# A change to a kernel

A Trainium2 kernel in raw Bass. Each change is traced through the code before it is run; then its result is given, and at the end why.

## The inputs

From the reference program:

~~~python
kernel_name = 'mk_decoder_preln_d2_seqx_r8_2ca469'
~~~

The reference program's inputs, by name, type and shape:

~~~text
x: float32 [8, 256, 256]
ctx_2048: float32 [8, 64, 256]
mask_BxSx4224_bf0: bool [8, 256, 528]
L0_attn_wq: float32 [256, 256]
L0_attn_bq: float32 [256]
L0_attn_wk: float32 [256, 256]
L0_attn_bk: float32 [256]
L0_attn_wv: float32 [256, 256]
L0_attn_bv: float32 [256]
L0_attn_wo: float32 [256, 256]
L0_attn_bo: float32 [256]
L0_xattn_wq: float32 [256, 256]
L0_xattn_wk: float32 [256, 256]
L0_xattn_wv: float32 [256, 256]
L0_xattn_wo: float32 [256, 256]
L0_ffn_router_weight: float32 [8, 256]
L0_ffn_w_in: float32 [8, 1024, 256]
L0_ffn_w_out: float32 [8, 256, 512]
L0_ffn_bias: float32 [256]
L1_attn_Wq: float32 [16, 256, 16]
L1_attn_bq: float32 [16, 16]
L1_attn_Wk: float32 [4, 256, 16]
L1_attn_bk: float32 [4, 16]
L1_attn_Wv: float32 [4, 256, 16]
L1_attn_bv: float32 [4, 16]
L1_xattn_Wq: float32 [256, 256]
L1_xattn_bq: float32 [256]
L1_xattn_Wkv: float32 [256, 512]
L1_xattn_bkv: float32 [512]
L1_xattn_Wp: float32 [256, 256]
L1_xattn_bp: float32 [256]
L1_ffn_w_router: float32 [256, 16]
L1_ffn_we1: float32 [16, 256, 128]
L1_ffn_we3: float32 [16, 256, 128]
L1_ffn_we2: float32 [16, 128, 256]
L1_ffn_ws1: float32 [256, 512]
L1_ffn_ws3: float32 [256, 512]
L1_ffn_ws2: float32 [512, 256]
~~~

## The kernel

This version passes the check below. Parts that the changes do not touch are left out, as marked.

~~~python
from contextlib import ExitStack
import numpy as np
import concourse.bass as bass
from concourse import mybir
F32 = mybir.dt.float32
BF = mybir.dt.bfloat16
I32 = mybir.dt.int32
ALU = mybir.AluOpType
ACT = mybir.ActivationFunctionType
AX = mybir.AxisListType.X
MAGIC = 12582912.0
BIG = 3.0e38
LN255 = float(np.log(255.0))
B, S, D, H, T = 8, 256, 256, 16, 16
class Signals:
# ... lines 16 to 20 left out
    def up(self, kind, *ix, by=1):
        if kind not in self.sem:
            self.sem[kind] = self.ctx.enter_context(self.nc.semaphore("s_" + kind))
        n = self.count.get(kind, 0) + by
        self.count[kind] = n
        if self.building:
            assert self.value[(kind, *ix)] == n, (kind, ix)
        else:
            assert (kind, *ix) not in self.value, (kind, ix)
            self.value[(kind, *ix)] = n
        return self.sem[kind], by
    def landing(self, kind, *ix):
        return self.up(kind, *ix, by=16)
    def at(self, kind, *ix):
        if any(type(i) is int and i < 0 for i in ix):
            return None
        if not self.building:
            return None
        return kind, self.value[(kind, *ix)]
class Queue:
    def __init__(self, e, sig, own):
        self.e, self.sig, self.seen, self.own, self.n = e, sig, {}, own, 0
    def wait_ge(self, *events):
        for ev in events:
            if ev is None:
                continue
            kind, v = ev
            if self.seen.get(kind, 0) < v:
                self.seen[kind] = v
                self.e.wait_ge(self.sig.sem[kind], v)
    def step(self):
        self.n += 1
        return self.sig.up(self.own, self.n)
    def chain(self):
        return self.sig.at(self.own, self.n) if self.n else None
class Tally:
# ... lines 57 to 60 left out
    iota = dma_start = indirect_dma_start = then_inc = wait_ge = same
# ... lines 62 to 65 left out
        self.sig, self.of = sig, {}
# ... lines 67 to 69 left out
    def take(self, ring, key, until):
        n = self.turn.get(ring, 0)
        self.turn[ring] = n + 1
        b = ring[n % len(ring)]
        before, self.until[b] = self.until[b], until
        self.of[key] = b
        return b, [self.sig.at(*k) for k in before]
def bc(ap, dim, n):
    shape = list(ap.shape)
    ix = tuple(slice(None) for _ in range(dim)) + (None,)
    return ap[ix].to_broadcast(shape[:dim] + [n] + shape[dim:])
# ... lines 81 to 93 left out
def decoder(nc, I, out):
    with ExitStack() as ctx:
        sig = Signals(nc, ctx)
        up, landing, at = sig.up, sig.landing, sig.at
        banks = Banks(sig)
        def sb(name, shape, dt=F32):
            return ctx.enter_context(nc.sbuf_tensor(name, shape, dt))
        PS = [ctx.enter_context(nc.psum_tensor(f"ps{i}", [128, 512], F32)) for i in range(8)]
# ... lines 102 to 104 left out
        xn = sb("xn", [128, 2, D])
        st = sb("st", [128, T, 6])
# ... lines 107 to 112 left out
        slotc = sb("slotc", [128, 1])
# ... lines 114 to 117 left out
        aux = sb("aux", [128, 1024])
        W = sb("W", [128, 24576])
        ctxT = sb("ctxT", [128, 2, 512])
        ctxNw = sb("ctxN", [128, 8 * D])
        ctxV, ctxQ = ctxNw[:, 0:1024].rearrange("p (c d) -> p c d", c=4), halves(ctxNw[:, 1024:2048])
# ... lines 123 to 131 stand in the diff
        b_v = [small(256), W[:, 19235:19299]]
        w_o0, b_o0 = halves(small(512)), small(256)
# ... lines 134 to 136 left out
        we13, we2 = halves(W[:, 0:8192]), W[:, 8192:12288]
        ws13, ws2 = halves(W[:, 12288:14336]), W[:, 14336:15360].rearrange("p (c n) -> p c n", c=4)
        w_r1 = halves(W[:, 15360:15392])
        o = 15392
# ... lines 141 to 147 stand in the diff
        sv = ctxNw[:, 1536:1540]
        def rows_of(name):
# ... lines 150 to 158 left out
        def x_ready(s, t):
            return [at("x" if t < 2 else "x1" if t < 8 else "x2", 0) if s == 0 else None,
                    at("x_a0", t) if s == 1 else None, at("x_c0", t) if s == 2 else None,
                    at("x_e", 0, t, 1) if s == 3 else None, at("x_a1", t) if s == 4 else None,
                    at("x_c1", t) if s == 5 else None]
# ... lines 164 to 170 stand in the diff
            q.wait_ge(*x_ready(s, t))
            e.bn_stats(st[:, t, :], x[:, t, :]).then_inc(*q.step())
            q.wait_ge(q.chain())
            e.bn_aggr(mv[:, t, :], st[:, t, :]).then_inc(*q.step())
# ... lines 175 to 179 left out
        def ln_norm1(q, s, t, base=()):
# ... lines 181 to 183 left out
            q.wait_ge(at("rstd", s, t), at("ve", s, t), *base)
            q.e.tensor_scalar(normed(s, t), x[:, t, :], mv[:, t, 0:1], rstd[:, t:t + 1],
                              ALU.subtract, ALU.mult).then_inc(*up("xn", s, t))
# ... lines 187 to 192 left out
        def ln_norm(q, s, p, base=()):
# ... lines 194 to 212 left out
        def router_mms(q, L, p, ring):
            NE, w = (8, w_r0) if L == 0 else (16, w_r1)
# ... lines 215 to 219 left out
        def router_copy(q, L, p):
            NE = 8 if L == 0 else 16
            q.wait_ge(at("lg", L, p), *ends(1 if L == 0 else 4))
            q.e.copy(Lg[L][:, 2 * p:2 * p + 2, :], PS[banks.of["lg", L, p]][:, 0:2 * NE].rearrange("p (j e) -> p j e", j=2)).then_inc(
                *up("lgs", L, p))
        def ends(s):
            if s == 0:
                return []
            if s == 1:
                return [at("x_a0", T - 1), at("f1t", 0, B - 1, 1), at("ps2", 0, B - 1, 3, 2), at("pv", 0, B - 1, 3),
                        at("consts", "all")]
            if s == 2:
                return [at("x_c0", T - 1), *ends(1)]
            if s == 3:
                return [at("down", 0, 38), at("u_t", 0, 38), at("up", 0, 38), at("x_t", 0, 38), at("x_b0", T - 1)] + y_stored(0)
# ... lines 235 to 243 stand in the diff
                    g.pop(0)
                n -= 1
        class Attention:
# ... lines 247 to 276 left out
                self.DQ = nc.dram_tensor(f"q_parts{L}", (2, 3, 128, 512), BF, kind="Internal").ap()
                self.DK = nc.dram_tensor(f"k_parts{L}", (2, 3, self.KR, 512 if L == 0 else 256), BF, kind="Internal").ap()
# ... lines 279 to 615 left out
            def sp_stack(self, q, b):
# ... lines 617 to 623 left out
                def rows(D, c, n):
# ... lines 625 to 683 left out
        class Cross0:
# ... lines 685 to 816 left out
            def gpsimd(self, q):
                self.pool_front(q, 0)
                for b in range(B):
# ... lines 820 to 825 left out
                    if b > 1:
                        steps([experts[0].pool_scatter(q, b - 2)], 99)
# ... lines 828 to 834 stand in the diff
                self.NX, self.NY = (3, 2) if L == 0 else (4, 4)
                wr = Work(work, *((4640, 5476) if L == 0 else (8460, 9700)))
                wk = Work(work, 0, 4640 if L == 0 else 8460)
                def te(w, n=NE, dt=F32):
                    return w(T * n, dt).rearrange("p (t e) -> p t e", e=n)
# ... lines 840 to 843 left out
                self.idx = te(wr, K).bitcast(I32)
                self.G, self.Ib = te(wk), te(wk)
                self.s1 = wk(2 * T).rearrange("p (a t) -> p a t", a=2)
                if L == 0:
# ... lines 848 to 871 stand in the diff
                self.rsh, self.rso = (1, 2, 3, 4), (5, 6, 7)
                self.row_max = NE * RS
                self.ln = 2 if L == 0 else 5
                self.base = lambda: ends(2 if L == 0 else 5)
                self.w_in = lambda: [at("w_m0", "d")] if L == 0 else [at("w_m1", "1")]
            def pe_slots(self, q):
                L, NT, NC, HD = self.L, self.NT, self.NC, self.HD
                regs = {}
                for i in range(NT + 3):
                    if i < NT:
                        s = i
                        bk, free = banks.take(self.ra, ("x_t", L, s), [("xT", L, s)])
                        q.wait_ge(at(f"ld{s % self.NX}", L, s), *free)
                        for k in range(2):
                            mm = q.e.transpose(PS[bk][:, 128 * k:128 * k + 128], self.XB[s % self.NX][:, 128 * k:128 * k + 128], idf[:, :])
                        mm.then_inc(*up("x_t", L, s))
                    if 1 <= i <= NT:
# ... lines 889 to 891 left out
                        bks = []
                        for c in range(n):
# ... lines 894 to 900 stand in the diff
                                mm = q.e.matmul(PS[bks[c]][:, 0:N], self.XT[s % 2][:, k, :],
                                                w[:, k, bass.ds(regs[s] + 512 * c if c else regs[s], N)],
# ... lines 903 to 911 left out
                    if i >= 3:
# ... lines 913 to 920 left out
                        mm.then_inc(*up("down", L, s))
            def y_by(self, s):
                return "y_d" if self.L == 1 or s % 2 else "y_a"
            def pe_rank(self, q, p, ring):
                L, NE = self.L, self.NE
                b, free = banks.take(ring, ("rank", L, p), [("rank_d", L, p)])
                q.wait_ge(at("sel", L, p), at("consts", "all"), *free)
                q.e.matmul(PS[b][:, 0:2 * NE], upb[:, :], self.selb[:, 2 * p:2 * p + 2, :].rearrange("p t e -> p (t e)"),
                           start=True, stop=False, skip_group_check=True)
                q.e.matmul(PS[b][:, 0:2 * NE], oneb[:, :], self.cb[:, 2 * p:2 * p + 2, :].rearrange("p t e -> p (t e)"),
# ... lines 931 to 954 stand in the diff
                for i in range(4):
                    bk, free = banks.take(self.rso, ("sh_o", 4 * blk + i), [("x_s", 4 * blk + i)])
                    q.wait_ge(at("sh_m", blk, 3), *free)
                    mm = pair_mms(q, PS[bk][:, 0:256], [(self.sU[c][:, 128 * i:128 * i + 128], ws2[:, c, :]) for c in range(4)])
                    mm.then_inc(*up("sh_o", 4 * blk + i))
# ... lines 960 to 967 stand in the diff
                        steps([self.pe_shared(q, blk)], 99)
            def dve_rank_init(self, q):
                L, e = self.L, q.e
                q.wait_ge(*ends(1 if L == 0 else 4))
                for i in range(self.NE):
                    e.memset(self.base1[:, i:i + 1], float(RS * i + 1)).then_inc(*q.step())
                e.memset(self.cb[:, 0, :], 0.0).then_inc(*q.step())
                e.memset(self.rep, BIG).then_inc(*up("rep", L))
            def dve_rank_a(self, q, p):
                L, e, K, Sel, v8, rep, lg = self.L, q.e, self.K, self.Sel, self.v8, self.rep, Lg[self.L]
                ts = slice(2 * p, 2 * p + 2)
# ... lines 979 to 982 left out
                e.tensor_copy(rep[:, ts, 0:K], v8[:, ts, 0:K]).then_inc(*q.step())
# ... lines 984 to 989 left out
                e.tensor_tensor(Sel[:, ts, :], Sel[:, ts, :], lg[:, ts, :], ALU.not_equal).then_inc(*q.step())
                q.wait_ge(q.chain())
                e.tensor_copy(self.selb[:, ts, :], Sel[:, ts, :]).then_inc(*q.step())
# ... lines 993 to 997 left out
            def dve_rank_b(self, q, p):
                L, e, Ia, w8 = self.L, q.e, self.Ia, self.w8
                ts = slice(2 * p, 2 * p + 2)
                q.wait_ge(at("rank", L, p))
                e.tensor_tensor(Ia[:, ts, :], PS[banks.of["rank", L, p]][:, 0:2 * self.NE].rearrange("p (t e) -> p t e", t=2),
                                bc(self.base1, 1, 2), ALU.add).then_inc(*up("rank_d", L, p))
                yield
                q.wait_ge(at("rank_d", L, p))
                e.tensor_tensor(Ia[:, ts, :], Ia[:, ts, :], self.Sel[:, ts, :], ALU.mult).then_inc(*q.step())
                yield
                q.wait_ge(q.chain())
                for t in (2 * p, 2 * p + 1):
# ... lines 1010 to 1016 stand in the diff
                def do(inst):
                    inst.then_inc(*q.step())
# ... lines 1019 to 1033 stand in the diff
                while s < NE:
                    e.tensor_tensor(ot[:, s:NE], cu[:, s:NE], cu[:, 0:NE - s], ALU.add).then_inc(*q.step())
                    do(e.tensor_copy(ot[:, 0:s], cu[:, 0:s]))
                    cu, ot = ot, cu
# ... lines 1038 to 1040 left out
                e.tensor_tensor(self.shift, self.shift, self.base1, ALU.subtract).then_inc(*q.step())
                cv, col = self.cmp, self.col
                do(e.tensor_scalar(cv, cu, slotc[:, :], None, ALU.is_le))
                do(e.tensor_reduce(col[:, 0:1], cv, AX, ALU.add))
                e.tensor_scalar(col[:, 0:1], col[:, 0:1], NE - 1.0, 1024.0 if L == 0 else 256.0, ALU.min, ALU.mult).then_inc(*q.step())
                do(e.tensor_scalar(ce, ce, -128.0, float(RS), ALU.mult, ALU.add))
# ... lines 1047 to 1055 stand in the diff
                e.tensor_tensor(lg, lg, v8[:, :, 0:1].to_broadcast([128, T, NE]), ALU.subtract).then_inc(*up("lg_d", L))
                yield
                yield
                q.wait_ge(at("lg_e", L))
                e.tensor_tensor(G, lg, Sel, ALU.mult).then_inc(*q.step())
                yield
                q.wait_ge(q.chain())
                e.tensor_reduce(self.s1[:, 0, :], G, AX, ALU.add).then_inc(*q.step())
                yield
                q.wait_ge(q.chain())
                e.reciprocal(self.s1[:, 1, :], self.s1[:, 0, :]).then_inc(*q.step())
                yield
                q.wait_ge(q.chain())
                e.scalar_tensor_tensor(out=G, in0=G, scalar=1.0 if L == 0 else 0.8, in1=bc(self.s1[:, 1, :], 2, NE),
                                       op0=ALU.mult, op1=ALU.mult).then_inc(*q.step())
                yield
                for j in range(K):
                    q.wait_ge(q.chain())
                    e.tensor_tensor(Ib, Ia, w8[:, :, j:j + 1].to_broadcast([128, T, NE]), ALU.is_equal).then_inc(*q.step())
                    yield
                    q.wait_ge(q.chain())
                    e.tensor_tensor(Ib, Ib, G, ALU.mult).then_inc(*q.step())
                    yield
# ... lines 1079 to 1084 stand in the diff
                q.wait_ge(q.chain())
                e.tensor_tensor(Ib, Ib, Sel, ALU.mult).then_inc(*q.step())
                yield
                q.wait_ge(q.chain())
                for t in range(T):
                    e.max(w8[:, t, :], Ib[:, t, :]).then_inc(*q.step())
                    if t % 4 == 3:
                        yield
                q.wait_ge(q.chain())
                e.tensor_scalar(self.idy, w8[:, :, 0:K], -1.0, None, ALU.add).then_inc(*up("idy", L))
            def dve_slots(self, q):
# ... lines 1096 to 1101 stand in the diff
                        src = PS[banks.of["up", L, s, 1]][:, 0:HD] if L == 0 else PS[banks.of["up", L, s, 0]][:, HD:2 * HD]
                        q.wait_ge(at("silu", L, s))
                        q.e.tensor_tensor(self.Ub[s % 2], self.Ub[s % 2], src, ALU.mult).then_inc(*up("u", L, s))
                    if 2 <= i <= NT + 1:
                        s = i - 2
                        q.wait_ge(at("u_t", L, s), at("down", L, s - 2), *self.base())
                        q.e.tensor_copy(self.UT[s % 2], PS[banks.of["u_t", L, s]][:, 0:HD]).then_inc(*up("uT", L, s))
                    if i >= 3:
                        self.y_copy(q, i - 3, "y_d", q.e.tensor_copy)
# ... lines 1111 to 1117 stand in the diff
                    q.wait_ge(at("sh_s", blk, c), at("sh_b", blk, c), at("sh_o", 4 * blk - 1), *self.base())
                    q.e.tensor_tensor(self.sU[c], self.sS[c % 2], PS[banks.of["sh_b", blk, c]][:, :], ALU.mult).then_inc(*up("sh_m", blk, c))
                    yield
                for i in range(4):
                    t = 4 * blk + i
                    q.wait_ge(at("sh_o", t), at("xn", 5, t))
                    q.e.scalar_tensor_tensor(out=x[:, t, :], in0=PS[banks.of["sh_o", t]][:, 0:256], scalar=0.2, in1=x[:, t, :],
                                             op0=ALU.mult, op1=ALU.add).then_inc(*up("x_s", t))
# ... lines 1126 to 1140 stand in the diff
                        beside = [self.dve_shared(q, blk)]
                        steps(beside, 4)
                        for t in range(4 * blk - 4, 4 * blk):
                            self.add(q, t)
                            steps(beside, 1)
                    for t in range(12, 16):
# ... lines 1147 to 1156 stand in the diff
                        q.e.activation(Lg[L], Lg[L], ACT.Exp).then_inc(*up("lg_e", L))
                    if i < NT:
                        s = i
                        q.wait_ge(at("x_t", L, s), at("up", L, s - 2), *self.base())
                        q.e.copy(self.XT[s % 2], halves(PS[banks.of["x_t", L, s]][:, 0:256])).then_inc(*up("xT", L, s))
                    if 1 <= i <= NT:
                        s = i - 1
                        q.wait_ge(at("up", L, s), at("u_t", L, s - 2), *self.base())
# ... lines 1165 to 1170 left out
            def act_shared(self, q, blk):
                for c in range(4):
                    q.wait_ge(at("sh_a", blk, c), at("sh_m", blk, c - 2) if c > 1 else at("sh_m", blk - 1, c + 2), *self.base())
                    q.e.activation(self.sS[c % 2], PS[banks.of["sh_a", blk, c]][:, :], ACT.Silu).then_inc(*up("sh_s", blk, c))
                    yield
            def pool_scatter(self, q, p):
                L, K = self.L, self.K
# ... lines 1178 to 1189 stand in the diff
                    q.e.memset(kM, 0.0).then_inc(*up("kM0"))
                    for t in range(T):
# ... lines 1192 to 1226 stand in the diff
        vT, vq = halves(kvw(1024)), halves(kvw(512, BF))
        def kv_base():
            return ends(3)
# ... lines 1230 to 1341 left out
        class Cross1:
# ... lines 1343 to 1385 left out
            def pe_pv(self, q, t, hp):
                n = 8 * t + hp
                if hp == 0:
                    _, free = banks.take(self.bO, ("c1_pv", t), [("c1_On", t)])
# ... lines 1390 to 1436 left out
            def dve_queries(self, q, t):
# ... lines 1438 to 1446 left out
                e.tensor_scalar(s4, am, 1.0 / 127.0, 4e-8, ALU.mult, ALU.max).then_inc(*q.step())
                yield
                q.wait_ge(q.chain(), at("c1_exp", t - 2, H - 1))
                e.tensor_scalar(self.sq[t % 2], s4, 0.25, None, ALU.mult).then_inc(*q.step())
                e.tensor_scalar(self.nsq[t % 2], s4, -0.25, None, ALU.mult).then_inc(*up("c1_sq", t))
# ... lines 1452 to 1454 left out
                e.tensor_tensor(q3, q3, bc(rq, 2, 16), ALU.mult).then_inc(*q.step())
                yield
                q.wait_ge(q.chain())
                e.tensor_scalar(qf, qf, MAGIC, MAGIC, ALU.add, ALU.subtract).then_inc(*up("c1_qr", t))
            def dve_max(self, q, t, h):
                q.wait_ge(at("c1_s", t, h), at("c1_nb", t - 1, h), *ends(4))
                q.e.tensor_reduce(self.mm[:, h:h + 1], PS[banks.of["c1_s", t, h]][:, :], AX, ALU.max).then_inc(*up("c1_mx", t, h))
            def dve_round(self, q, n):
                q.wait_ge(at("c1_exp", *self.unit(2 * n + 1)), at("c1_at", n - 2))
                q.e.tensor_scalar(self.ei[n % 2], self.ee[n % 3], MAGIC, MAGIC, ALU.add, ALU.subtract).then_inc(*up("c1_ei", n))
            def dve_on(self, q, t):
                q.wait_ge(at("c1_rs", t), at("c1_pv", 8 * t + 7), at("c1_ot", t - 1))
                q.e.tensor_tensor(heads(self.On, 16), heads(PS[7][:, 0:256], 16), bc(self.rs, 2, 16), ALU.mult).then_inc(*up("c1_On", t))
            def vector(self, q):
# ... lines 1469 to 1474 stand in the diff
                experts[1].dve_rank_init(q)
                queries, rank = [self.dve_queries(q, 0)], []
                steps(queries, 99)
                for i, (t, h) in enumerate(self.rounds):
# ... lines 1479 to 1535 left out
            def pool_Q3(self, q, t):
                q.wait_ge(at("c1_qr", t), at("c1_z"), at("c1_qt", t - 1))
                q.e.tensor_scalar(self.Q3[:, :, 0:48].rearrange("p h (c d) -> p h c d", d=16), bc(heads(self.qf, 16), 2, 3), 127.0, -127.0,
                                  ALU.min, ALU.max).then_inc(*up("c1_Q3", t))
            def pool_nb(self, q, t, h):
                q.wait_ge(at("c1_mx", t, h), at("c1_sq", t), at("c1_exp", t - 1, h))
                q.e.tensor_scalar(self.nb[:, h:h + 1], self.mm[:, h:h + 1], self.nsq[t % 2][:, h:h + 1], LN255, ALU.mult, ALU.add).then_inc(
# ... lines 1543 to 1548 stand in the diff
                        self.pool_nb(q, *self.unit(i - 1))
                    if h in (6, 7) and self.ln5(t) is not None:
                        ln_pow1(q, 5, 2 * self.ln5(t) + h - 6)
                    if h == 10 and t + 1 < T:
                        self.pool_Q3(q, t + 1)
                    if h == 11 and t < T:
                        q.wait_ge(at("x_a1", t), at("w_cr1", "bp"), at("xn", 4, t))
                        q.e.tensor_tensor(x[:, t, :], x[:, t, :], bp1, ALU.add).then_inc(*up("c1_xb", t))
                    if h in (12, 13) and self.ln4(t):
                        ln_pow1(q, 4, 2 * self.ln4(t) + h - 12)
                    if h == 13 and self.ln5(t - 1) is not None:
# ... lines 1560 to 1566 stand in the diff
        def tensor_program(q):
            attention[0].tensor(q)
            cross0.tensor(q)
# ... lines 1570 to 1573 left out
        def vector_program(q):
# ... lines 1575 to 1577 left out
            e.tensor_copy(idf[:, :], W[:, 0:128]).then_inc(*q.step())
            e.tensor_copy(idb[:, :], W[:, 0:128]).then_inc(*q.step())
            e.tensor_copy(maskQ[:, :], W[:, 128:256]).then_inc(*q.step())
            e.tensor_copy(maskK[:, :], W[:, 256:384]).then_inc(*q.step())
            e.tensor_copy(upb[:, :], W[:, 384:512]).then_inc(*q.step())
            e.memset(oneb[:, :], 1.0).then_inc(*q.step())
            e.memset(zt256, 0.0).then_inc(*up("consts", "z256"))
            q.wait_ge(at("iota"))
            e.tensor_copy(slotc[:, :], sloti).then_inc(*up("consts", "all"))
# ... lines 1587 to 1607 left out
        def sync_program(q):
            e = q.e
            xd, od = I["x"].rearrange("(t p) d -> p t d", p=128), out.rearrange("(t p) d -> p t d", p=128)
            def late(dst, src, *name):
                return lambda: e.dma_start(dst, src).then_inc(*landing(*name))
            e.dma_start(x[:, 0:2, :], xd[:, 0:2, :]).then_inc(*landing("x", 0))
            e.dma_start(W[:, 0:512], I["c_sq"]).then_inc(*landing("c", "sq"))
            e.dma_start(w_att[0], rows_of("w_att0")).then_inc(*landing("w_att", 0))
            e.dma_start(b_qk[0], I["b_qk0"]).then_inc(*landing("w_att", "qk"))
            e.dma_start(b_v[0], spread("b_v0")).then_inc(*landing("w_att", "b"))
            attention[0].sp_rows(q)
            e.dma_start(x[:, 2:8, :], xd[:, 2:8, :]).then_inc(*landing("x1", 0))
# ... lines 1620 to 1622 left out
            attention[0].sync(q, [
                [late(x[:, 8:16, :], xd[:, 8:16, :], "x2", 0)],
                [late(w_o0, rows_of("w_o0"), "w_o0", "w"), late(b_o0, spread("b_o0"), "w_o0", "b"),
# ... lines 1626 to 1632 stand in the diff
            e.dma_start(wout0.rearrange("p (c n) -> p c n", c=32), I["w_out0"].rearrange("(c p) n -> p c n", p=128)).then_inc(*landing("w_m0", "d"))
            experts[0].sync(q)
            q.wait_ge(at("down", 0, 38))
            e.dma_start(w_att[1], rows_of("w_att1")).then_inc(*landing("w_at1", "w"))
            e.dma_start(b_qk[1], I["b_qk1"]).then_inc(*landing("w_at1", "qk"))
            e.dma_start(b_v[1], spread("b_v1")).then_inc(*landing("w_at1", "b"))
            attention[1].sp_rows(q)
            e.dma_start(wq1, rows_of("w_q1")).then_inc(*landing("w_cr1", "q"))
            e.dma_start(wkv, rows_of("w_kv1")).then_inc(*landing("w_cr1", "kv"))
            e.dma_start(wp1, rows_of("w_p1")).then_inc(*landing("w_cr1", "p"))
            e.dma_start(bq1, spread("b_q1")).then_inc(*landing("w_cr1", "bq"))
            e.dma_start(bkv, spread("b_kv1")).then_inc(*landing("w_cr1", "bkv"))
            e.dma_start(bp1, spread("b_p1")).then_inc(*landing("w_cr1", "bp"))
            attention[1].sync(q, [[], [],
                [late(ws13, rows_of("ws13"), "w_m1", "s")],
                [late(ws2, I["ws2"].rearrange("(c p) n -> p c n", p=128), "w_m1", "t")],
                [late(w_r1, rows_of("w_r1"), "w_m1r", "r")],
# ... lines 1650 to 1659 stand in the diff
            program(Queue(Tally(), sig, name))
        sig.build()
# ... lines 1662 to 1669 left out
def constants():
# ... lines 1671 to 1678 left out
        for _ in range(3):
# ... lines 1680 to 1687 left out
    rows = np.ones((15, H, S), np.float32)
# ... lines 1689 to 1726 left out
def kernel(**inputs):
# ... lines 1728 to 1731 left out
    I = {k: nc.dram_tensor(f"in_{k}", v.shape, mybir.dt.from_np(v.dtype), kind="ExternalInput").ap()
# ... lines 1733 to 1737 left out
~~~

## The check

Each version is built for the chip and then run in the instruction-level simulator with its race detector on. The run must end, and the outputs must be finite and agree with the reference within bounds. A version can fail by a data race, a semaphore race, a deadlock, NaN or inf, wrong values, a read of memory that it has not written, or a refusal by the build. The simulator fills memory that was never written with NaN and refuses most reads of bytes that still belong to an earlier tile.

## Change 1, to the kernel above

~~~diff
--- before.py
+++ after.py
@@ -123,9 +123,11 @@
         work = sb("work", [128, 9700])
         SM = sb("SM", [128, 5392])
         RS = 2048 + 128
-        NROW = 16 * RS + 128
-        XS = nc.dram_tensor("xs_scratch", (NROW, D), F32, kind="Internal").ap()
-        YS = nc.dram_tensor("ys_scratch", (79 * 128, D), F32, kind="Internal").ap()
+        XW = D + 8
+        XS = [nc.dram_tensor("xs_scratch0", (8 * RS + 128, D), F32, kind="Internal").ap(),
+              nc.dram_tensor("xs_scratch1", (16 * RS + 128, XW), F32, kind="Internal").ap()]
+        YS = [nc.dram_tensor("ys_scratch0", (39 * 128, D), F32, kind="Internal").ap(),
+              nc.dram_tensor("ys_scratch1", (512 + 4 * S * B, D), F32, kind="Internal").ap()]
         small = Work(SM, 0, 5136)
         w_att = [halves(small(1536)), halves(W[:, 18464:19232])]
         b_qk = [small(4), W[:, 19232:19235]]
@@ -141,7 +143,10 @@
         wq1, wkv, wp1 = halves(W[:, o:o + 512]), halves(W[:, o + 512:o + 1536]), halves(W[:, o + 1536:o + 2048])
         bq1, bkv, bp1 = W[:, o + 2048:o + 2304], W[:, o + 2304:o + 2816], W[:, o + 2816:o + 3072]
         zt256, sloti = SM[:, 5136:5392], work[:, 9364:9365].bitcast(I32)
-        xall = [work[:, 5604:9700].rearrange("p (t n) -> p t n", t=T), W[:, 19616:23712].rearrange("p (t n) -> p t n", t=T)]
+        xall = [work[:, 5604:9700].rearrange("p (t n) -> p t n", t=T), W[:, 19616:19616 + T * XW].rearrange("p (t n) -> p t n", t=T)]
+        zt1 = W[:, 19616 + T * XW:19616 + (T + 1) * XW]
+        yt = [W[:, 19616 + 4 * D * i:19616 + 4 * D * i + 4 * D] for i in range(4)]
+        ext_i, seq_i, seq = aux[:, 0:64].bitcast(I32), aux[:, 64:144].bitcast(I32), aux[:, 144:224]
         Lg = [work[:, 5476:5604].rearrange("p (t n) -> p t n", t=T), ctxNw[:, 1608:1864].rearrange("p (t n) -> p t n", t=T)]
         kM = SM[:, 0:4096].bitcast(BF).rearrange("p (h n) -> p h n", h=H)
         Vq = ctxNw[:, 1024:1536].bitcast(BF).rearrange("p (c n) -> p c n", c=4)
@@ -164,7 +169,7 @@
         def xnT_read(s, p):
             return [None, at("vv", 0, p), at("c0_s", p, 1), at("lg", 0, p), at("vv", 1, p), at("c1_q", 2 * p + 1)][s]
         def normed(s, t):
-            return xall[0 if s == 2 else 1][:, t, :] if s in (2, 5) else xn[:, t % 2, :]
+            return xall[0 if s == 2 else 1][:, t, 0:D] if s in (2, 5) else xn[:, t % 2, :]
         ln_before = {}
         def ln_stat(q, s, t):
             e = q.e
@@ -235,9 +240,10 @@
             if s == 4:
                 return [at("x_a1", T - 1), at("f1t", 1, B - 1, 1), at("ps2", 1, B - 1, 3, 2), at("pv", 1, B - 1, 3)]
             return [at("x_c1", T - 1), at("c1_s", T - 1, H - 1), at("c1_ot", T - 1), at("c1_o", T - 1)]
+        stored = ("st", "su")
         def y_stored(L):
             NT, NY = ((39, 2), (79, 4))[L]
-            return [at(f"st{i}", L, (NT - 1 - i) // NY * NY + i) for i in range(NY)]
+            return [at(f"{stored[L]}{i}", (NT - 1 - i) // NY * NY + i) for i in range(NY)]
         def steps(g, n=1):
             while n and g:
                 if next(g[0], "end") == "end":
@@ -828,7 +834,7 @@
                 steps([experts[0].pool_scatter(q, B - 2)], 99)
         class Experts:
             def __init__(self, L):
-                self.L = L
+                self.L, self.rows_out = L, []
                 self.NE, self.K, self.NT, self.NC = (8, 2, 39, 4) if L == 0 else (16, 4, 79, 1)
                 NE, K, NT = self.NE, self.K, self.NT
                 self.HD = HD = 128 * self.NC
@@ -848,24 +854,27 @@
                     self.gk = ctxNw[:, 1544:1576].rearrange("p (t e) -> p t e", e=K)
                     self.idy = ctxNw[:, 1576:1608].rearrange("p (t e) -> p t e", e=K).bitcast(I32)
                 else:
-                    self.gk, self.idy = te(wk, K), te(wk, K).bitcast(I32)
+                    self.gk = te(wk, K)
                 self.ce, self.cf, self.endt, self.shift = [wk(NE) for _ in range(4)]
                 self.col, self.offrow = wk(2), wk(256)[0:1, :].bitcast(I32)
                 self.tails = wk(NE)[0:1, :].bitcast(I32)
                 self.offs, self.rows = self.offrow[:, 0:128], self.offrow[:, 128:256]
-                self.XB = [wk(256) for _ in range(self.NX)]
+                self.XB = [wk(256 if L == 0 else XW) for _ in range(self.NX)]
                 self.XT = [halves(wk(256)) for _ in range(2)]
                 self.cmp = wk(NE)
                 if L == 0:
                     self.YG = [SM[:, 4096 + 256 * i:4352 + 256 * i] for i in range(4)] + [ctxNw[:, 256 * i:256 * i + 256] for i in range(4)]
                 else:
-                    self.YG = [xall[1][:, i, :] for i in range(16)]
+                    self.YG = [yt[i // 4][:, 256 * (i % 4):256 * (i % 4) + 256] for i in range(16)]
                 self.Ub = [wk(HD) for _ in range(2)]
                 self.UT = [wk(HD) for _ in range(2)]
                 self.YB = [wk(256) for _ in range(self.NY)]
                 if L == 1:
                     self.sU = [wk(512) for _ in range(4)]
                     self.sS = [wk(512) for _ in range(2)]
+                    self.El, self.own = aux[:, 224:232].rearrange("p (t e) -> p t e", t=2), aux[:, 232:312]
+                    self.cmpt = wk(NT * NE).rearrange("p (t e) -> p t e", e=NE)
+                    self.dm, self.dst = [wk(5) for _ in range(self.NY)], [wk(1).bitcast(I32) for _ in range(self.NY)]
                 self.rl = (0, 1)
                 self.rh = (1, 2, 3, 4) if L == 0 else (1, 2, 3)
                 self.ra, self.rt, self.ro = (0,), (5,), (6, 7)
@@ -894,7 +903,7 @@
                             bk, free = banks.take(self.rh, ("up", L, s, c), [("u", L, s)])
                             q.wait_ge(*free)
                             bks.append(bk)
-                        q.wait_ge(at("xT", L, s), at("offs", L), *self.w_in())
+                        q.wait_ge(at("xT", L, s), at("plan", L, "offs"), *self.w_in())
                         regs[s] = q.e.value_load(self.offs[0:1, s:s + 1], min_val=0, max_val=7168 if L == 0 else 3840)
                         for c in range(n):
                             for k in range(2):
@@ -931,24 +940,31 @@
                            start=False, stop=True, skip_group_check=True).then_inc(*up("rank", L, p))
             def pe_route(self, q):
                 L, NE = self.L, self.NE
+                shared = [self.pe_shared(q, 0)] if L == 1 else []
+                steps(shared, 4)
                 ln_turn(q, self.ln, B - 1, self.rl)
+                steps(shared)
                 router_mms(q, L, B - 1, self.rl)
+                steps(shared, 2)
                 self.pe_rank(q, B - 1, self.rl)
-                b, free = banks.take(self.rl, ("tot", L), [("tot_d", L)])
+                b, free = banks.take(self.rl, ("tot", L), [("plan", L, "tot_d")])
                 q.wait_ge(*free)
                 q.e.matmul(PS[b][:, 0:NE], oneb[:, :], self.cb[:, T, :], start=True, stop=True).then_inc(*up("tot", L))
-                b, free = banks.take(self.rl, ("row", L), [("offs", L)])
-                q.wait_ge(at("col", L), *free)
+                steps(shared)
+                b, free = banks.take(self.rl, ("row", L), [("plan", L, "offs")])
+                q.wait_ge(at("plan", L, "col"), *free)
                 for i in range(2):
                     mm = q.e.transpose(PS[b][0:1, 128 * i:128 * i + 128], self.col[:, i:i + 1], idf[:, :])
                 mm.then_inc(*up("row", L))
+                steps(shared, 99)
             def pe_shared(self, q, blk):
                 xs = [xnT[:, k, 512 * blk:512 * blk + 512] for k in range(2)]
                 for c in range(4):
                     ba, fa = banks.take(self.rsh, ("sh_a", blk, c), [("sh_s", blk, c)])
-                    bb, fb = banks.take(self.rsh, ("sh_b", blk, c), [("sh_m", blk, c)])
                     q.wait_ge(at("xnT", 5, 2 * blk), at("xnT", 5, 2 * blk + 1), *self.w_in(), *fa)
                     pair_mms(q, PS[ba][:, :], [(ws13[:, k, 128 * c:128 * c + 128], xs[k]) for k in range(2)]).then_inc(*up("sh_a", blk, c))
+                    yield
+                    bb, fb = banks.take(self.rsh, ("sh_b", blk, c), [("sh_m", blk, c)])
                     q.wait_ge(*fb)
                     pair_mms(q, PS[bb][:, :], [(ws13[:, k, 512 + 128 * c:640 + 128 * c], xs[k]) for k in range(2)]).then_inc(*up("sh_b", blk, c))
                     yield
@@ -960,8 +976,6 @@
                     yield
             def tensor(self, q):
                 self.pe_route(q)
-                if self.L == 1:
-                    steps([self.pe_shared(q, 0)], 99)
                 self.pe_slots(q)
                 if self.L == 1:
                     for blk in range(1, 4):
@@ -1010,7 +1024,14 @@
                     e.max(w8[:, t, :], Ia[:, t, :]).then_inc(*q.step())
                 yield
                 q.wait_ge(q.chain())
-                e.tensor_scalar(self.idx[:, ts, :], w8[:, ts, 0:self.K], -1.0, None, ALU.add).then_inc(*up("idx", L, p))
+                if L == 0:
+                    e.tensor_scalar(self.idx[:, ts, :], w8[:, ts, 0:self.K], -1.0, None, ALU.add).then_inc(*up("idx", L, p))
+                    return
+                e.tensor_scalar(self.idx[:, ts, :], w8[:, ts, 0:self.K], -1.0, None, ALU.add).then_inc(*q.step())
+                e.tensor_scalar(self.El, w8[:, ts, 0:self.K], 1.0 / RS, -0.5 - 0.5 / RS, ALU.mult, ALU.add).then_inc(*q.step())
+                yield
+                q.wait_ge(q.chain(), at("c1_z", 1))
+                e.tensor_scalar(xall[1][:, ts, D:D + 4], self.El, MAGIC, MAGIC, ALU.add, ALU.subtract).then_inc(*up("idx", L, p))
             def dve_route(self, q):
                 L, e, NE, K, NT = self.L, q.e, self.NE, self.K, self.NT
                 G, Sel, Ia, Ib, v8, w8, lg = self.G, self.Sel, self.Ia, self.Ib, self.v8, self.w8, Lg[L]
@@ -1019,15 +1040,18 @@
                     q.wait_ge(q.chain())
                 ln_stats(q, self.ln, B - 1)
                 ln_norm(q, self.ln, B - 1, self.base())
+                shared = [self.dve_shared(q, 0)] if L == 1 else []
+                steps(shared)
                 steps([self.dve_rank_a(q, B - 1)], 99)
+                steps(shared)
                 steps([self.dve_rank_b(q, B - 1)], 99)
                 ce, cf, endt = self.ce, self.cf, self.endt
                 q.wait_ge(at("tot", L), *self.base())
                 e.scalar_tensor_tensor(out=self.tails, in0=PS[banks.of["tot", L]][0:1, 0:NE], scalar=-1.0, in1=self.base1[0:1, :],
-                                       op0=ALU.add, op1=ALU.add).then_inc(*up("tails", L))
+                                       op0=ALU.add, op1=ALU.add).then_inc(*up("plan", L, "tails"))
                 e.tensor_scalar(ce, PS[banks.of["tot", L]][:, 0:NE], 1.0 / 128.0, 127.0 / 128.0 - 0.5 + 1.0 / 512.0, ALU.mult, ALU.add).then_inc(
-                    *up("tot_d", L))
-                q.wait_ge(at("tot_d", L))
+                    *up("plan", L, "tot_d"))
+                q.wait_ge(at("plan", L, "tot_d"))
                 do(e.tensor_scalar(ce, ce, MAGIC, MAGIC, ALU.add, ALU.subtract))
                 do(e.tensor_copy(endt, ce))
                 cu, ot, s = endt, cf, 1
@@ -1047,9 +1071,25 @@
                 do(e.tensor_tensor(cv, cv, ce, ALU.mult))
                 do(e.tensor_reduce(col[:, 1:2], cv, AX, ALU.add))
                 e.scalar_tensor_tensor(out=col[:, 1:2], in0=slotc[:, :], scalar=128.0, in1=col[:, 1:2], op0=ALU.mult, op1=ALU.add).then_inc(
-                    *up("col", L))
+                    *up("plan", L, "col"))
+                steps(shared)
                 q.wait_ge(at("row", L))
-                e.tensor_scalar(self.offrow, PS[banks.of["row", L]][0:1, 0:256], float(NE * RS), None, ALU.min).then_inc(*up("offs", L))
+                e.tensor_scalar(self.offrow, PS[banks.of["row", L]][0:1, 0:256], float(NE * RS), None, ALU.min).then_inc(*up("plan", L, "offs"))
+                steps(shared)
+                if L == 1:
+                    do(e.tensor_tensor(self.cmpt, bc(cu, 1, NT), bc(seq[:, 0:NT], 2, NE), ALU.is_le))
+                    e.tensor_reduce(self.own[:, 0:NT], self.cmpt, AX, ALU.add).then_inc(*q.step())
+                    for i in range(self.NY):
+                        e.tensor_scalar(self.dm[i][:, 4:5], slotc[:, :], 128.0 * i, None, ALU.add).then_inc(*q.step())
+                steps(shared, 99)
+            def dve_place(self, q, s):
+                L, i = self.L, s % self.NY
+                xb, dm = self.XB[s % self.NX], self.dm[i]
+                q.wait_ge(at(f"ld{s % self.NX}", L, s), q.chain())
+                q.e.scalar_tensor_tensor(out=dm[:, 0:4], in0=xb[:, D:D + 4], scalar=self.own[:, s:s + 1], in1=xb[:, D + 4:D + 8],
+                                         op0=ALU.is_equal, op1=ALU.mult).then_inc(*up("place", L, s, 0))
+                q.wait_ge(at("place", L, s, 0), at(f"su{i}", s - self.NY))
+                q.e.tensor_reduce(self.dst[i], dm, AX, ALU.max).then_inc(*up("place", L, s, 1))
             def dve_gates(self, q):
                 L, e, NE, K = self.L, q.e, self.NE, self.K
                 G, Sel, Ia, Ib, v8, w8, lg = self.G, self.Sel, self.Ia, self.Ib, self.v8, self.w8, Lg[L]
@@ -1079,6 +1119,8 @@
                     q.wait_ge(q.chain())
                     e.tensor_reduce(self.gk[:, :, j], Ib, AX, ALU.add).then_inc(*q.step())
                     yield
+                if L == 1:
+                    return
                 q.wait_ge(q.chain())
                 e.tensor_tensor(Ib, Ia, bc(self.shift, 1, T), ALU.add).then_inc(*q.step())
                 yield
@@ -1096,6 +1138,8 @@
                 L, NT, HD = self.L, self.NT, self.HD
                 gates = [self.dve_gates(q)]
                 for i in range(1, NT + 3):
+                    if L == 1 and i <= NT:
+                        self.dve_place(q, i - 1)
                     steps(gates)
                     if i <= NT:
                         s = i - 1
@@ -1111,7 +1155,7 @@
             def y_copy(self, q, s, by, copy):
                 L, i = self.L, s % self.NY
                 if self.y_by(s) == by:
-                    q.wait_ge(at("down", L, s), at(f"st{i}", L, s - self.NY), *self.base())
+                    q.wait_ge(at("down", L, s), at(f"{stored[L]}{i}", s - self.NY), *self.base())
                     copy(self.YB[i], PS[banks.of["down", L, s]][:, 0:256]).then_inc(*up(by, L, s))
             def dve_shared(self, q, blk):
                 for c in range(4):
@@ -1126,15 +1170,13 @@
                     yield
             def add(self, q, t):
                 L, K = self.L, self.K
-                q.wait_ge(at(f"g{t % 4}", L, t, K - 1), at("x_b0", t) if L == 0 else at("x_s", t))
+                q.wait_ge(at(f"g{t % 4}", L, t, K - 1) if L == 0 else at(f"ld{t % 4}", 2, t), at("x_b0", t) if L == 0 else at("x_s", t))
                 for j in range(K):
                     q.wait_ge(q.chain(), at("x_e", L, t, j - 1))
                     q.e.scalar_tensor_tensor(out=x[:, t, :], in0=self.YG[(K * t + j) % len(self.YG)], scalar=self.gk[:, t, j:j + 1],
                                              in1=x[:, t, :], op0=ALU.mult, op1=ALU.add).then_inc(*up("x_e", L, t, j))
             def vector(self, q):
                 self.dve_route(q)
-                if self.L == 1:
-                    steps([self.dve_shared(q, 0)], 99)
                 self.dve_slots(q)
                 if self.L == 1:
                     for blk in range(1, 4):
@@ -1147,10 +1189,12 @@
                         self.add(q, t)
             def scalar(self, q):
                 L, NT, HD = self.L, self.NT, self.HD
+                shared = [self.act_shared(q, 0)] if L == 1 else []
+                steps(shared, 2)
                 ln_copy(q, self.ln, B - 1)
+                steps(shared)
                 router_copy(q, L, B - 1)
-                if L == 1:
-                    steps([self.act_shared(q, 0)], 99)
+                steps(shared, 99)
                 for i in range(NT + 3):
                     if i == 2:
                         q.wait_ge(at("lg_d", L))
@@ -1178,12 +1222,13 @@
                 for t in (2 * p, 2 * p + 1):
                     for j in range(K):
                         q.wait_ge(at("idx", L, p), at("xn", self.ln, t))
-                        q.e.indirect_dma_start(XS, bass.IndirectOffsetOnAxis(ap=self.idx[:, t, j:j + 1], axis=0),
+                        q.e.indirect_dma_start(XS[L], bass.IndirectOffsetOnAxis(ap=self.idx[:, t, j:j + 1], axis=0),
                                                xall[L][:, t, :], None).then_inc(*landing("sc", L, t, j))
                         yield
             def gpsimd(self, q):
                 L, K = self.L, self.K
                 ln_pow(q, self.ln, B - 1)
+                steps(self.rows_out, 99)
                 steps([self.pool_scatter(q, B - 1)], 99)
                 if L == 0:
                     q.wait_ge(*self.base())
@@ -1192,35 +1237,38 @@
                         q.wait_ge(at("x_c0", t), at("w_xa", "r"), at("xn", 2, t))
                         q.e.tensor_tensor(x[:, t, :], x[:, t, :], b_m0, ALU.add).then_inc(*up("x_b0", t))
                 else:
-                    for t in range(T):
-                        self.fetch(q, t)
+                    for n in range(self.NT):
+                        q.wait_ge(at("y_d", L, n), at("place", L, n, 1))
+                        q.e.indirect_dma_start(YS[1], bass.IndirectOffsetOnAxis(ap=self.dst[n % self.NY], axis=0),
+                                               self.YB[n % self.NY], None).then_inc(*landing(f"su{n % self.NY}", n))
             def fetch(self, q, t):
                 L, K = self.L, self.K
-                q.wait_ge(*y_stored(L), at("sc", L, T - 1, K - 1), at("idy", L), at("x_b0", T - 1) if L == 0 else None)
+                q.wait_ge(*y_stored(L), at("sc", L, T - 1, K - 1), at("idy", L), at("x_b0", T - 1))
                 q.wait_ge(at("x_e", L, t - 4, K - 1))
                 for j in range(K):
-                    q.e.indirect_dma_start(self.YG[(K * t + j) % len(self.YG)], None, YS[0:128 * self.NT, :],
+                    q.e.indirect_dma_start(self.YG[(K * t + j) % len(self.YG)], None, YS[0],
                                            bass.IndirectOffsetOnAxis(ap=self.idy[:, t, j:j + 1], axis=0)).then_inc(*landing(f"g{t % 4}", L, t, j))
             def sync(self, q):
                 L, NT, NX, NY = self.L, self.NT, self.NX, self.NY
                 def load(s):
-                    q.wait_ge(at("sc", L, T - 1, self.K - 1), at("zt", L, self.NE - 1), at("offs", L))
+                    q.wait_ge(at("sc", L, T - 1, self.K - 1), at("zt", L, self.NE - 1), at("plan", L, "offs"))
                     row = q.e.value_load(self.rows[0:1, s:s + 1], min_val=0, max_val=self.row_max)
-                    q.wait_ge(at("x_t", L, s - NX), *self.base())
-                    q.e.dma_start(self.XB[s % NX], XS[bass.ds(row, 128), :]).then_inc(*landing(f"ld{s % NX}", L, s))
-                q.wait_ge(at("tails", L), at("zt", 0, 7) if L else at("dummy", 1))
+                    q.wait_ge(at("x_t", L, s - NX), at("place", L, s - NX, 0) if L else None, *self.base())
+                    q.e.dma_start(self.XB[s % NX], XS[L][bass.ds(row, 128), :]).then_inc(*landing(f"ld{s % NX}", L, s))
+                q.wait_ge(at("plan", L, "tails"), at("zt", 0, 7) if L else at("dummy", 0))
+                zeros = zt1 if L else zt256
                 for i in range(self.NE):
                     row = q.e.value_load(self.tails[0:1, i:i + 1], min_val=0, max_val=self.NE * RS - 128)
-                    q.e.dma_start(XS[bass.ds(row, 128), :], zt256).then_inc(*landing("zt", L, i))
+                    q.e.dma_start(XS[L][bass.ds(row, 128), :], zeros).then_inc(*landing("zt", L, i))
                 for i in range(NX - 1):
                     load(i)
                 for i in range(NT + 3):
                     if i + NX - 1 < NT:
                         load(i + NX - 1)
-                    if i >= 3:
+                    if i >= 3 and L == 0:
                         s = i - 3
                         q.wait_ge(at(self.y_by(s), L, s))
-                        q.e.dma_start(YS[128 * s:128 * s + 128, :], self.YB[s % NY]).then_inc(*landing(f"st{s % NY}", L, s))
+                        q.e.dma_start(YS[0][128 * s:128 * s + 128, :], self.YB[s % NY]).then_inc(*landing(f"st{s % NY}", s))
         kvw = Work(W, 0, 12288)
         kv_f, kv_am, kv_s, kv_r = kvw(512), kvw(16), kvw(16), kvw(16)
         K3 = kvw(512, BF).rearrange("p (h c) -> p h c", c=64)
@@ -1469,6 +1517,10 @@
                 e = q.e
                 q.wait_ge(*ends(4))
                 e.memset(self.Q3, 0.0).then_inc(*up("c1_z"))
+                e.memset(zt1, 0.0).then_inc(*q.step())
+                q.wait_ge(at("iota", 1))
+                e.tensor_copy(seq, seq_i).then_inc(*q.step())
+                e.tensor_copy(xall[1][:, :, D + 4:D + 8], ext_i.rearrange("p (t j) -> p t j", j=4)).then_inc(*up("c1_z", 1))
                 q.wait_ge(at("kv_Vq"), at("w_cr1", "bp"))
                 for k in range(2):
                     e.tensor_scalar(wp1[:, k, :], wp1[:, k, :], sv[:, k:k + 1], None, ALU.mult).then_inc(*up("c1_wp", k))
@@ -1543,6 +1595,9 @@
                     *up("c1_nb", t, h))
             def gpsimd(self, q):
                 rows_out = []
+                q.wait_ge(*ends(4))
+                q.e.iota(ext_i, pattern=[[512, T], [1, 4]], base=512, channel_multiplier=4).then_inc(*q.step())
+                q.e.iota(seq_i, pattern=[[1, 80]], base=0, channel_multiplier=0).then_inc(*up("iota", 1))
                 self.pool_Q3(q, 0)
                 for i, (t, h) in enumerate(self.rounds):
                     if 1 <= i < self.N + 1:
@@ -1560,7 +1615,7 @@
                         rows_out.append(experts[1].pool_scatter(q, self.ln5(t - 1)))
                     if h % 2 == 0:
                         steps(rows_out)
-                steps(rows_out, 99)
+                experts[1].rows_out = rows_out
         attention = [Attention(0), Attention(1)]
         cross0, cross1 = Cross0(), Cross1()
         experts = [Experts(0), Experts(1)]
@@ -1626,7 +1681,7 @@
                  late(w_xa, rows_of("w_xa0"), "w_xa", "w")],
                 [late(ctxT[:, :, :], rows_of("ctxT"), "w_xa", "T"), late(b_m0, spread("b_m0"), "w_xa", "m"),
                  late(w_r0, rows_of("w_r0"), "w_xa", "r")] +
-                [late(XS[NE * RS:NE * RS + 128, :], zt256, "dummy", i) for i, NE in enumerate((8, 16))],
+                [late(XS[0][8 * RS:8 * RS + 128, :], zt256, "dummy", 0)],
                 *[[w] for w in win]])
             q.wait_ge(*ends(1))
             e.dma_start(win0[:, 1, 4096:8192], win_d[:, 1, 4096:8192]).then_inc(*landing("w_m0", "c"))
@@ -1650,10 +1705,17 @@
                 [late(we2.rearrange("p (c n) -> p c n", c=16), I["we2"].rearrange("(c p) n -> p c n", p=128), "w_m1", "2")]])
             q.wait_ge(*ends(4), at("kv_Vq"), at("kv_q"), at("kv_kM", 3, 1))
             e.dma_start(we13, rows_of("we13")).then_inc(*landing("w_m1", "1"))
+            q.wait_ge(at("c1_z", 1))
+            e.dma_start(XS[1][16 * RS:16 * RS + 128, :], zt1).then_inc(*landing("dummy", 1))
             experts[1].sync(q)
-            for t in range(T):
-                q.wait_ge(at("x_e", 1, t, 3))
-                e.dma_start(od[:, t, :], x[:, t, :]).then_inc(*landing("out", t))
+            q.wait_ge(*y_stored(1), at("dummy", 1))
+            for t in range(T + 4):
+                q.wait_ge(at("x_e", 1, t - 4, 3))
+                if t < T:
+                    rows = YS[1][512 + 512 * t:1024 + 512 * t, :].rearrange("(p j) d -> p (j d)", j=4)
+                    e.dma_start(yt[t % 4], rows).then_inc(*landing(f"ld{t % 4}", 2, t))
+                if t >= 4:
+                    e.dma_start(od[:, t - 4, :], x[:, t - 4, :]).then_inc(*landing("out", t - 4))
             q.wait_ge(at("out", T - 1))
         programs = {"pe": tensor_program, "dve": vector_program, "act": scalar_program, "pool": gpsimd_program, "sp": sync_program}
         for name, program in programs.items():
~~~

### Trace

1. Hunks in order.
- `XS`, `YS` become one DRAM tensor per layer; layer 1 rows of `XS` are `XW` = 264 wide.
- `xall[1]` grows to 16·264; `zt1`, `yt` and the `aux` views `ext_i`, `seq_i`, `seq` appear.
- `normed` is sliced to `0:D`; `stored` names semaphores `st*`/`su*`.
- `Experts` gets `El`, `own`, `cmpt`, `dm`, `dst`; `offs`, `tails`, `tot_d`, `col` merge into semaphore `plan`.
- Shared-expert block 0 is interleaved into routing on PE, DVE and ACT.
- `dve_rank_b` writes expert ids; `dve_place` computes destinations.
- Pool scatters `YB` by `dst`; leftover `rows_out` moves to the experts' Pool program.
- SP: loads from `XS[L]`, zero tails from `zeros`, waits on `dummy`, final `yt` loads.
- Cross1 gains a memset, copies and two iotas; the `dummy` DMAs are split.

2. Space. `xall[1]` ends at 19616+4224 = 23840 and `zt1` at 24104, below 24576. Layer 1 `wk`: 512+32+64+64+2+256+16 = 946; `XB` 1056, `XT` 512, `cmp` 16, `Ub`/`UT` 512, `YB` 1024 give 4066; `sU`/`sS` 3072 give 7138; `cmpt` 1264 and `dm`/`dst` 24 give 8426, within 8460. Lines 840 to 843 are left out, as are other users of `aux` and of the top of `W`; neither is guessed at.

3. Index values. `El` is (RS·e+1+r)/RS − 0.5 − 0.5/RS = e − 0.5 + (r+0.5)/2176, which `MAGIC` rounds to e. `ext_i` holds 512+512t+4p+j, at most 8703, and `YS[1]` has 8704 rows. The final read `"(p j) d -> p (j d)"` puts row j of token p at column 256j, as `YG` expects. Padding rows are zero, so `dm[:, 4:5]` = slot+128i wins the max and lands in rows 0..511. Each (token, j) row is written once, so the read-back is defined.

4. Routing interleave: can PE, ACT and DVE block each other? PE issues sh_a0, sh_b0, sh_a1, sh_b1, `ln_turn`, sh_a2, router, sh_b2, sh_a3, rank, tot, sh_b3, row, sh_o. ACT runs two Silus, `ln_copy`, a third Silu, `router_copy`, the fourth. DVE runs sh_m0, rank_a, sh_m1, rank_b, plan, sh_m2, offs, sh_m3.
If the ring `(1, 2, 3, 4)` starts at bank 3, sh_a1 sits in bank 1 and its release `sh_s 0 1` precedes `ln_copy` on ACT. sh_a2 needs `sh_s 0 0`; sh_b2 needs `sh_m 0 0`, ahead of rank_a; sh_a3 needs xnT or lgs; sh_b3 needs `sh_m 0 1`, which follows rank_a. A start at bank 1 also unwinds: a router in bank 1 needs `sh_s 0 2`, reached after sh_m0. A start at bank 2 with `ln_turn` in bank 1 would block on `sh_m 0 1`, but sh_a/sh_b take banks in pairs, and layer 0's `up` takes appear to come in pairs too. Other users of the ring are not shown. No cycle follows from the printed lines.

5. Semaphore names. `plan` counts tails, tot_d, col, offs, all on DVE. `place` is DVE only. `su{i}` for n waits through `at(f"su{i}", s - self.NY)` before `dst[i]` or `YB[i]` is rewritten. `y_stored(1)` names n = 76, 77, 78 and 75 for i = 0, 1, 2, 3, the last of each slot.

6. Slot loop. At i = 1, `dve_place(0)` waits for `ld0`; a middle trip s = 40 waits for su of 36, whose `y_d` came at i = 39, before i = 41; the last is s = 78. `load` for s waits for `x_t` and `place ... 0` of s−4 before overwriting `XB`. The int32 `tensor_reduce` uses max, so no low-precision sum is involved; the Trainium skill does not say that DVE may not write int32 from it.

7. `zt1` and its readers. `e.memset(zt1, 0.0)` precedes the DVE copy that raises `c1_z` 1, and SP has `q.wait_ge(at("c1_z", 1))` before the dummy DMA. The SBUF source is written before it is read.

8. The dummy rows of `XS[1]`. Writer: `e.dma_start(XS[1][16 * RS:16 * RS + 128, :], zt1).then_inc(*landing("dummy", 1))`, on SP just before `experts[1].sync(q)`. Reader: `load(s)`, through `XS[L][bass.ds(row, 128), :]`, with row clamped by `ALU.min` to 16·2176 = 34816 for blocks past the last expert. Do such blocks occur? There are 8192 rows, or 64 full blocks, plus at most 15 more: 79 needs nearly the worst rounding. About 72 are expected to be active, so trips near s = 72..78 read exactly the dummy rows.

9. Which wait orders that read after that write? `load` waits for `sc`, `zt` (1, 15), `plan offs`, `x_t`, `place` and the base. The head of `sync` waits `at("zt", 0, 7) if L else at("dummy", 0)`, so for L = 1 the dummy event is not named. Before the change, layer 0 waited for `at("dummy", 1)`, which covered both layers' dummy rows; that wait has gone with the split. The only wait left is `q.wait_ge(*y_stored(1), at("dummy", 1))`, after all 79 loads.

10. Does sharing the SP queue close it? The Trainium skill's DMA page says two DMAs through the same engine are not ordered, and that a dependent DMA must wait for the first one's completion semaphore. It also says a semaphore increment lands after earlier writes of its SDMA engine, so the later `zt` completions could cover the dummy write on silicon if both use all 16 engines. That is a side effect of engine spread, not a wait on the writer's semaphore; a detector that follows increments and waits sees none. The kernel's own separate semaphores for `ld0..3`, `w_m1`/`w_m1r` and `x`/`x1`/`x2` suggest that it does not count on completion order between DMAs.

11. Remaining places. `yt` overwrites `xall[1]` only after `y_stored(1)`, behind every scatter and transpose. `yt[t % 4]` is reloaded after `x_e(1, t-4, 3)`. The output loop at t = 19 stores token 15. The `rows_out` leftovers, at most 63 steps, drain in 99.

12. Weighing. The arithmetic, spaces and traced orders hold. The one open access is the load of layer 1's dummy rows against the DMA that fills them, with no intervening wait on `dummy` 1. A DRAM data race is the forecast; the main doubt is whether the detector credits completion order on the SP queue.

Verdict before the run: it fails with a data race (chance of passing: 30 in 100).

### Result

The version passed the check. It also gave the right result on a Trainium2 chip.

## Why change 1 passed

A near version deadlocked:

~~~text
DeadlockException: Deadlock detected!
simulate(): machine quiescent with 16 timeline(s) still parked — deadlock:
  Core 0: DVE waits for ACT, ACT waits for DVE.
  Core 0: DVE is stuck at I-17291 (TensorTensor, kernel.py:1147): s_silu (
~~~

From that version to this one:

~~~diff
--- before.py
+++ after.py
@@ -1041,5 +1041,5 @@
                 ln_stats(q, self.ln, B - 1)
                 ln_norm(q, self.ln, B - 1, self.base())
-                shared = self.shared = [self.dve_shared(q, 0)] if L == 1 else []
+                shared = [self.dve_shared(q, 0)] if L == 1 else []
                 steps(shared)
                 steps([self.dve_rank_a(q, B - 1)], 99)
@@ -1082,4 +1082,5 @@
                     for i in range(self.NY):
                         e.tensor_scalar(self.dm[i][:, 4:5], slotc[:, :], 128.0 * i, None, ALU.add).then_inc(*q.step())
+                steps(shared, 99)
             def dve_place(self, q, s):
                 L, i = self.L, s % self.NY
@@ -1136,5 +1137,5 @@
             def dve_slots(self, q):
                 L, NT, HD = self.L, self.NT, self.HD
-                gates = self.shared + [self.dve_gates(q)]
+                gates = [self.dve_gates(q)]
                 for i in range(1, NT + 3):
                     if L == 1 and i <= NT:
@@ -1170,5 +1171,5 @@
             def add(self, q, t):
                 L, K = self.L, self.K
-                q.wait_ge(at(f"g{t % 4}", L, t, *((K - 1,) if L == 0 else ())), at("x_b0", t) if L == 0 else at("x_s", t))
+                q.wait_ge(at(f"g{t % 4}", L, t, K - 1) if L == 0 else at(f"ld{t % 4}", 2, t), at("x_b0", t) if L == 0 else at("x_s", t))
                 for j in range(K):
                     q.wait_ge(q.chain(), at("x_e", L, t, j - 1))
@@ -1713,5 +1714,5 @@
                 if t < T:
                     rows = YS[1][512 + 512 * t:1024 + 512 * t, :].rearrange("(p j) d -> p (j d)", j=4)
-                    e.dma_start(yt[t % 4], rows).then_inc(*landing(f"g{t % 4}", 1, t))
+                    e.dma_start(yt[t % 4], rows).then_inc(*landing(f"ld{t % 4}", 2, t))
                 if t >= 4:
                     e.dma_start(od[:, t - 4, :], x[:, t - 4, :]).then_inc(*landing("out", t - 4))
~~~

The interleaving of shared block 0 could most easily have broken at `lg_d`. ACT waits `q.wait_ge(at("lg_d", L))` at `i == 2`, before its Silu for slot 1. `dve_gates` raises `lg_d`, and `dve_slots` advances the first generator in `gates` by one step per trip.

Four single `steps(shared)` calls in `dve_route` run the four `sh_m` parts. The closing `steps(shared, 99)` finishes the `x_s` part, so `gates = [self.dve_gates(q)]` stands first and can raise `lg_d` at trip 1, before the wait on `silu` of slot 1.

The near version had no such drain and used `gates = self.shared + [self.dve_gates(q)]`. The four `x_s` steps then came first. The other two changed lines only move the read-back of `YS[1]` from the `g` to the `ld` semaphores, which this run never reaches. At trip 2 DVE waits for `silu` of slot 1 while ACT waits for `lg_d`. The message names DVE on `s_silu` at a TensorTensor and ACT waiting for DVE. It does not print ACT's event; of the printed waits before ACT's Silu for slot 1, `lg_d` is the only one that DVE has yet to raise. The deciding rule comes from the code: each engine's program runs in order, so the raiser must precede a wait that depends on it.

The dummy rows also hold: `load` waits for all `zt` increments, issued on SP after the dummy DMA.

The trace in hindsight. Step 9 listed `zt` among the waits of `load` but answered its question with the waits on `dummy` alone; step 10 went wrong in ruling `zt` out, and the forecast of step 12 rests on that. "A detector that follows increments and waits sees none" was assumed without support. The Trainium skill says a DMA's semaphore increment lands only after every earlier write of that SDMA engine. The dummy DMA and the `zt` DMAs all leave SP with 128 rows on both sides, so by its rule each uses 16 engines. The full count in `at("zt", L, self.NE - 1)` therefore covers the dummy write. Step 10 cited this and then dismissed it as "a side effect". The page's warning is that sharing a queue or engine does not by itself order two DMAs; here `load` also waits for a full count that covers the write. That the checker credits this is likely, since no message speaks of it.

No step visited `lg_d`. Step 4 stopped at the end of routing, and step 6 ran the slot loop for `ld`, `su`, `y_d`, `x_t` and `place` only. The printed ACT wait at `i == 2`, set against `steps(gates)`, would have shown the ordering that the near version broke.

To carry over. When work is interleaved as generators into an engine's loop, check that the step raising an event another engine awaits is reached before this engine waits on that engine's later output. For a DMA without its own wait, check whether a later same-queue DMA's full count, on the same SDMA engines, covers its write.
